# A change to a kernel

A Trainium2 kernel in Tile. Each change is traced through the code before it is run; then its result is given, and at the end why.

## The inputs

From the reference program:

~~~python
kernel_name = 'mk_seq_postln_d1_jaxref_r4_43dfb8'
~~~

The reference program's inputs, by name, type and shape:

~~~text
L0_attn_x: float32 [8, 1024, 256]
L0_attn_Wq: float32 [256, 1024]
L0_attn_bq: float32 [1024]
L0_attn_Wk: float32 [256, 1024]
L0_attn_bk: float32 [1024]
L0_attn_Wv: float32 [256, 1024]
L0_attn_bv: float32 [1024]
L0_attn_Wo: float32 [1024, 256]
L0_attn_bo: float32 [256]
L0_ffn_in_proj_w: float32 [768, 256]
L0_ffn_in_proj_b: float32 [768]
L0_ffn_out_proj_w: float32 [256, 256]
L0_ffn_out_proj_b: float32 [256]
L0_ffn_ln1_g: float32 [256]
L0_ffn_ln1_b: float32 [256]
L0_ffn_ln2_g: float32 [256]
L0_ffn_ln2_b: float32 [256]
L0_ffn_wg: float32 [256, 8]
L0_ffn_w1: float32 [8, 256, 1024]
L0_ffn_b1: float32 [8, 1024]
L0_ffn_w2: float32 [8, 1024, 256]
L0_ffn_b2: float32 [8, 256]
~~~

## The kernel

This version passes the check below. Parts that the changes do not touch are left out, as marked.

~~~python
from contextlib import ExitStack
import concourse.bass as bass
import concourse.tile as tile
from concourse import mybir
from concourse.masks import make_identity, make_upper_triangular
from concourse._compat import with_exitstack
FP = mybir.dt.float32
BF = mybir.dt.bfloat16
AF = mybir.ActivationFunctionType
ALU = mybir.AluOpType
AX = mybir.AxisListType
PSUM = bass.MemoryType.PSUM
P = 128
D = 256
DC = D // P
H1, C1 = 16, 64
HID = H1 * C1
L, N = 8, 1024
NT = L * N // P
NJ = N // P
E, FF = 8, 1024
FC = FF // P
CAP = L * N // E
EPS = 1e-5
MASKED = 1e30
@with_exitstack
def fused_kernel(ctx: ExitStack, tc: tile.TileContext, a: dict, out: bass.AP):
    nc = tc.nc
    const = ctx.enter_context(tc.tile_pool(name="const", bufs=1))
    small = ctx.enter_context(tc.tile_pool(name="small", bufs=4))
    ident = const.tile([P, P], FP, name="ident")
    make_identity(nc, ident)
    mhalf = const.tile([P, 1], FP, name="mhalf")
    nc.gpsimd.memset(mhalf, -0.5)
    dram = ctx.enter_context(tc.tile_pool(name="dram", bufs=1, space=bass.MemoryType.DRAM))
    x1_d = dram.tile([L * N, D], FP, name="x1_d")
    def norm_scalars(r):
        st = small.tile([P, 6], FP, name="st")
        nc.vector.bn_stats(out=st, in_=r)
        mv = small.tile([P, 2], FP, name="mv")
        nc.vector.bn_aggr(out=mv, in_=st)
        ve = small.tile([P, 1], FP, name="ve")
        nc.gpsimd.tensor_scalar(ve, mv[:, 1:2], EPS, None, ALU.add)
        rs = small.tile([P, 1], FP, name="rs")
        nc.gpsimd.tensor_tensor(rs, ve, mhalf, ALU.pow)
        return mv[:, 0:1], rs
    def normalise(o, r):
        mean, rs = norm_scalars(r)
        nc.vector.tensor_scalar(o, r, mean, rs, ALU.subtract, ALU.mult)
    phase_a(tc, a, ident, x1_d, norm_scalars)
    late = ctx.enter_context(tc.tile_pool(name="late", bufs=1))
    x1 = late.tile([P, NT, D], FP, name="x1")
    x1_v = x1_d.rearrange("(l j p) d -> p l j d", p=P, j=NJ)
    for j in range(NJ):
        nc.sync.dma_start(x1.rearrange("p (l j) d -> p l j d", j=NJ)[:, :, j, :], x1_v[:, :, j, :])
    y1 = late.tile([P, NT, D], FP, name="y1")
    w12 = late.tile([P, DC, E, D], FP, name="w12")
    b12 = late.tile([E, D], FP, name="b12")
    lg = late.tile([P, NT, E], FP, name="lg")
    phase_b(tc, a, ident, x1, y1, w12, b12, lg, normalise)
    phase_c(tc, a, ident, x1, y1, w12, b12, lg, normalise, out)
def phase_a(tc, a, ident, x1_d, norm_scalars):
    nc = tc.nc
    G = 4
    NR = 4
    with (
        tc.tile_pool(name="aw", bufs=1) as wp,
        tc.tile_pool(name="ax", bufs=2) as xp,
        tc.tile_pool(name="ae", bufs=8) as ep,
        tc.tile_pool(name="aone", bufs=1) as op,
        tc.tile_pool(name="apair", bufs=3, space=PSUM) as pq,
        tc.tile_pool(name="aps", bufs=1, space=PSUM) as pps,
        tc.manual_schedule(),
    ):
# ... lines 75 to 77 left out
        def load(t):
            xT = xp.tile([P, DC, P], FP, name="xT")
            nc.sync.dma_start(xT, xT_d[:, :, t * P : (t + 1) * P])
            xT_of[t] = xT
        load(0)
        w, bias = {}, {}
        for n in ("k", "v", "q"):
            w[n] = wp.tile([P, DC, HID], FP, name=f"w{n}")
            nc.sync.dma_start(w[n], a[f"W{n}"].rearrange("(c p) f -> p c f", p=P))
        for n in ("k", "q"):
            bias[n] = wp.tile([P, HID], FP, name=f"b{n}")
            nc.scalar.dma_start(bias[n], a[f"b{n}"].partition_broadcast(P))
        nc.vector.tensor_scalar(bias["q"], bias["q"], C1**-0.5, None, ALU.mult)
        bv = wp.tile([P, HID // P], FP, name="bv")
        nc.scalar.dma_start(bv, a["bv"].rearrange("(c p) -> p c", p=P), allow_slow_non_contiguous=True)
        wo = wp.tile([P, HID // P, D], FP, name="wo")
        nc.sync.dma_start(wo, a["Wo"].rearrange("(c p) d -> p c d", p=P))
        bo = wp.tile([P, D], FP, name="bo")
        nc.scalar.dma_start(bo, a["bo"].partition_broadcast(P))
        sel = wp.tile([P, 4, 32], BF, name="sel")
        late = wp.tile([P, 32], BF, name="late")
        scratch = ep.tile([P, 2, 512], FP, name="e")
# ... lines 100 to 108 left out
        HH = HID // 2
        lim = {}
        for n, big in (("hi", 3e38), ("lo", -3e38)):
            lim[n] = wp.tile([P, HH], FP, name=f"lim_{n}")
# ... lines 113 to 116 left out
        for i in range(2):
            R = wp.tile([P, 4, 8, C1], FP, name=f"R{i}")
            nc.vector.memset(R, 0.0)
            Rs.append(R)
            Lt = wp.tile([P, 16, 4, 32], FP, name=f"L{i}")
# ... lines 122 to 129 left out
            V = wp.tile([P, 2, H1, 4, 32], FP, name=f"V{i}")
# ... lines 131 to 134 left out
        nd = wp.tile([P, 2, HID], FP, name="nd")
        state = {}
        def proj_k(t, half):
            if half == 0:
                state["k", t] = xp.tile([P, HID], FP, name="k")
            k = state["k", t]
            cols = slice(half * 512, half * 512 + 512)
            ps = pps.tile([P, 512], FP, name="ps")
            for c in range(DC):
                nc.tensor.matmul(ps, xT_of[t][:, c, :], w["k"][:, c, cols], start=c == 0, stop=c == DC - 1)
            nc.vector.tensor_tensor(k[:, cols], ps, bias["k"][:, cols], ALU.add)
        def proj_v(t, half):
            if half == 0:
                state["vT", t] = op.tile([P, HID // P, P], FP, name="vT")
            vT = state["vT", t]
            ps = pps.tile([P, 512], FP, name="ps")
# ... lines 151 to 166 left out
        def spread_v(t, ww, part):
            src = state["vT", t].rearrange("p i (w u a b) -> p i w u a b", w=2, u=4, a=4)
            V = Vs[ww].rearrange("p j (i r) u (a b) -> p j i r u a b", r=2, a=4)
            for qd in (2 * part, 2 * part + 1):
                for aa in range(4):
                    nc.vector.tensor_copy(
                        V[32 * aa : 32 * aa + 32, qd % 2, :, qd // 2, :, aa, 0:4],
                        src[32 * qd : 32 * qd + 32, :, ww, :, aa, :],
                    )
        def proj_q(t, half):
            if half == 0:
                state["qm", t] = xp.tile([P, 2, HID], FP, name="qm")
            qm = state["qm", t]
            cols = slice(half * 512, half * 512 + 512)
            ps = pps.tile([P, 512], FP, name="ps")
            for c in range(DC):
                nc.tensor.matmul(ps, xT_of[t][:, c, :], w["q"][:, c, cols], start=c == 0, stop=c == DC - 1)
            nc.vector.scalar_tensor_tensor(
                qm[:, 0, cols], ps, C1**-0.5, bias["q"][:, cols], ALU.mult, ALU.add
            )
        def extrema(t, half):
            k = state["k", t]
            cols = slice(half * HH, half * HH + HH)
            hi = op.tile([P, HH], FP, name="hi")
            nc.vector.tensor_tensor_scan(hi, lim["hi"], k[:, cols], 0.0, ALU.min, ALU.max)
            lo = op.tile([P, HH], FP, name="lo")
            nc.vector.tensor_tensor_scan(lo, lim["lo"], k[:, cols], 0.0, ALU.max, ALU.min)
            state["hilo", t, half] = hi, lo
        def maxima(t, half):
            qm = state["qm", t]
            hi, lo = state["hilo", t, half]
            cols = slice(half * HH, half * HH + HH)
            nc.vector.tensor_tensor(hi, hi, qm[:, 0, cols], ALU.mult)
            nc.vector.tensor_tensor(lo, lo, qm[:, 0, cols], ALU.mult)
            nc.vector.tensor_tensor(qm[:, 1, cols], hi, lo, ALU.max)
        def build(t, r):
# ... lines 203 to 205 left out
            R = Rs[r % 2].rearrange("(x b s) c h i -> x b s c (h i)", b=4, s=2)
# ... lines 207 to 217 left out
        def scores(t, c, which):
            r = c // 2
            R, Lt = Rs[r % 2], Ls[r % 2]
            h0 = (c % 2) * G
            pair = [pq.tile([P, 2, 512], FP, name="pair") for _ in range(2)]
            bank = [pair[u // 2][:, u % 2, :] for u in range(4)]
            heads = range(2 * which, 2 * which + 2) if which < 2 else range(4)
            n = 64 if which < 2 else 32
            nb = 512 // n
            for u in range(4):
                pr = slice(32 * u, 32 * u + 32)
                nc.tensor.matmul(
                    bank[u].rearrange("p (n i) -> p n i", i=n)[:, :, 0:32],
                    sel[pr].rearrange("p a j -> p (a j)"),
                    late[pr, None, :].to_broadcast([32, nb, 32]),
                    start=True,
                    stop=False,
                    skip_group_check=True,
                )
            jb = 0 if which < 2 else 1
            for x, h in enumerate(heads):
                for u in range(4):
                    pr = slice(32 * u, 32 * u + 32)
                    nc.tensor.matmul(
                        bank[u][:, x * 4 * n : (x + 1) * 4 * n].rearrange("p (b i) -> p b i", i=n),
                        Lt[pr, 2 * (h0 + h) + jb].rearrange("p a j -> p (a j)"),
                        R[pr, :, h0 + h, 64 - n :],
                        start=False,
                        stop=x == len(heads) - 1,
                        skip_group_check=True,
                    )
            es = []
            for i in range(2):
                e = ep.tile([P, 2, 512], FP, name="e")
                nc.scalar.activation(e, pair[i], AF.Exp)
                es.append(e)
            state["e", t, c, which] = es
        def sums(t, c, which):
            ww = c // 4
            h0 = (c % 4) * G
            ps = pps.tile([P, 512], FP, name="sum")
# ... lines 259 to 280 left out
            if which == 0:
                state["S", t, c] = xp.tile([P, 4, G, C1], FP, name="S")
            S = state["S", t, c]
# ... lines 284 to 295 left out
        def divide(t, part):
            if part == 0:
                state["att", t] = op.tile([P, HID], FP, name="att")
            att = state["att", t]
            cols = slice(part * 256, part * 256 + 256)
            nc.vector.reciprocal(att[:, cols], nd[:, 1, cols])
            nc.vector.tensor_tensor(att[:, cols], att[:, cols], nd[:, 0, cols], ALU.mult)
        def store(t):
            nc.sync.dma_start(x1_d[t * P : (t + 1) * P, :], state["x1o", t])
        def turn(t, half):
            if half == 0:
                state["attT", t] = op.tile([P, HID // P, P], FP, name="attT")
            att, attT = state["att", t], state["attT", t]
            ps = pps.tile([P, 512], FP, name="ps")
            for i in range(4):
                c = 4 * half + i
                nc.tensor.transpose(ps[:, i * P : (i + 1) * P], att[:, c * P : (c + 1) * P], ident)
            nc.scalar.copy(attT[:, 4 * half : 4 * half + 4, :], ps)
        def residual(t):
            xr = xp.tile([P, D], FP, name="xr")
            nc.sync.dma_start(xr, x_d[:, t, :])
            state["xr", t] = xr
        def residual_bias(t):
            xr = state["xr", t]
            nc.vector.tensor_tensor(xr, xr, bo, ALU.add)
        def output(t, half):
            attT = state["attT", t]
            if half == 0:
                state["po", t] = pps.tile([P, 512], FP, name="ps")
            ps = state["po", t]
            for c in range(4 * half, 4 * half + 4):
                nc.tensor.matmul(
                    ps[:, :D], attT[:, c, :], wo[:, c, :], start=c == 0, stop=c == HID // P - 1
                )
            if half == 1:
                r = op.tile([P, D], FP, name="r")
                nc.vector.tensor_tensor(r, ps[:, :D], state["xr", t], ALU.add)
                state["r", t] = r, norm_scalars(r)
        def normal(t):
            r, (mean, rs) = state["r", t]
            o = xp.tile([P, D], FP, name="x1o")
            nc.vector.tensor_scalar(o, r, mean, rs, ALU.subtract, ALU.mult)
            state["x1o", t] = o
        between = {
            0: ("+", proj_k, 0), 1: ("+", proj_k, 1), 2: ("+", proj_q, 0), 3: ("+", proj_q, 1),
            4: ("+", proj_v, 0), 5: ("+", proj_v, 1), 6: ("-", output, 0), 7: ("-", output, 1),
        }
        after = {4: ("-", turn, 0), 5: ("-", turn, 1)}
        fill_a = {
            0: [("", spread_v, 1, 0)],
            2: [("--", normal)],
            1: [("-", divide, 2)],
            3: [("+", extrema, 0)],
            4: [("+", maxima, 0), ("-", residual)],
            5: [("+", maxima, 1), ("-", residual_bias)],
            6: [("+", spread_v, 0, 0)],
            7: [("", divide, 0)],
# ... lines 353 to 359 left out
        }
        def side(t, job):
            if job is None:
                return
            which, fn, *args = job
            tt = t + {"+": 1, "": 0, "-": -1, "--": -2}[which]
            if 0 <= tt < NT:
                fn(tt, *args)
# ... lines 368 to 371 left out
        for half in range(2):
# ... lines 373 to 379 left out
        before = None
        for t in range(NT + 1):
            live, more = t < NT, t + 1 < NT
            for c in range(8):
# ... lines 384 to 407 left out
                side(t, after.get(c))
        normal(NT - 1)
        store(NT - 1)
def phase_b(tc, a, ident, x1, y1, w12, b12, lg, normalise):
    nc = tc.nc
    HW = 64
    B = P // L
    with (
        tc.tile_pool(name="bw", bufs=1) as wp,
        tc.tile_pool(name="bbig", bufs=1) as bp,
        tc.tile_pool(name="bwork", bufs=2) as kp,
        tc.tile_pool(name="bexp", bufs=2) as ep,
        tc.tile_pool(name="bp2", bufs=2, space=PSUM) as p2,
        tc.tile_pool(name="bp1", bufs=2, space=PSUM) as p1,
    ):
        wi = wp.tile([P, DC, 3 * D], FP, name="wi")
        nc.sync.dma_start(wi, a["in_wT"].rearrange("(c p) f -> p c f", p=P))
        bqk = wp.tile([P, 4], FP, name="bqk")
        nc.sync.dma_start(bqk, a["in_b_qk"].rearrange("(c p) -> p c", p=P))
        nc.vector.tensor_scalar(bqk[:, 0:2], bqk[:, 0:2], HW**-0.5, None, ALU.mult)
        wout = wp.tile([P, DC, D], FP, name="wout")
        nc.sync.dma_start(wout, a["out_wT"].rearrange("(c p) f -> p c f", p=P))
        rows = {}
        for n in ("in_b_v", "out_b", "ln1_g", "ln1_b"):
            rows[n] = wp.tile([P, D], FP, name=f"row_{n}")
            nc.scalar.dma_start(rows[n], a[n].partition_broadcast(P))
        wg = wp.tile([P, DC, E], FP, name="wg")
        nc.sync.dma_start(wg, a["wg"].rearrange("(c p) e -> p c e", p=P))
        nc.sync.dma_start(b12, a["b2"])
        b1r = wp.tile([P, FC, E], FP, name="b1r")
        nc.sync.dma_start(b1r, a["b1T"].rearrange("(c p) e -> p c e", p=P))
        b1z = wp.tile([P, FC, E, E], FP, name="b1z")
        nc.gpsimd.memset(b1z, 0.0)
        nc.vector.tensor_copy(
            b1z.rearrange("p c e f -> p c (e f)")[:, :, 0 : E * E : E + 1], b1r
        )
        rep = wp.tile([B, P], FP, name="rep")
        nc.vector.tensor_copy(
            rep.rearrange("p (l n) -> p l n", n=B),
            ident[0:B, None, 0:B].to_broadcast([B, L, B]),
        )
        mask = wp.tile([P, P], FP, name="mask")
        pm = p2.tile([P, 512], FP, name="ps")
        nc.tensor.matmul(pm[:, :P], rep, rep, start=True, stop=True)
        nc.vector.tensor_scalar(mask, pm[:, :P], -1.0, MASKED, ALU.add, ALU.mult)
        def expert(e):
            pw = [p1.tile([P, 512], FP, name=f"sc{d}") for d in range(DC)]
            for piece in range(4):
                f0 = piece * 2 * P
                w1 = ep.tile([P, 2, D], FP, name="w1")
                nc.sync.dma_start(
                    w1, a["w1T"][e, f0 : f0 + 2 * P, :].rearrange("(c p) d -> p c d", p=P)
                )
                w2 = ep.tile([P, 2, D], FP, name="w2")
                nc.sync.dma_start(
                    w2, a["w2"][e, f0 : f0 + 2 * P, :].rearrange("(c p) d -> p c d", p=P)
                )
                for i in range(2):
                    fc = piece * 2 + i
                    for d in range(DC):
                        nc.tensor.matmul(
                            pw[d][:, :D],
                            w1[:, i, d * P : (d + 1) * P],
                            w2[:, i, :],
                            start=fc == 0,
                            stop=fc == FC - 1,
                        )
                    pbi = p2.tile([P, 512], FP, name="ps")
                    nc.tensor.matmul(pbi[0:E, :D], b1z[:, fc, e, :], w2[:, i, :], start=True, stop=True)
                    nc.vector.tensor_tensor(b12, pbi[0:E, :D], b12, ALU.add)
            for d in range(DC):
                nc.scalar.copy(w12[:, d, e, :], pw[d][:, :D])
        def block(c, i, qc, kc, x1T, oT):
            cols = slice(i * P, (i + 1) * P)
            pv = p2.tile([P, 512], FP, name="ps")
            for d in range(DC):
                nc.tensor.matmul(
                    pv[:, :P],
                    x1T[:, d, cols],
                    wi[:, d, 2 * D + c * P : 2 * D + (c + 1) * P],
                    start=d == 0,
                    stop=d == DC - 1,
                )
            v = kp.tile([P, P], FP, name="v")
            nc.vector.tensor_tensor(v, pv[:, :P], rows["in_b_v"][:, c * P : (c + 1) * P], ALU.add)
            s = kp.tile([P, 2, P], FP, name="s")
            for h in range(2):
                pr = slice(h * HW, (h + 1) * HW)
                pss = p1.tile([P, 512], FP, name=f"sc{h}")
                nc.tensor.matmul(
                    pss[:, :P], qc[pr, cols], kc[pr, cols], start=True, stop=True
                )
                nc.vector.tensor_tensor(s[:, h, :], pss[:, :P], mask, ALU.add)
            mx = kp.tile([P, 2], FP, name="mx")
            nc.vector.tensor_reduce(mx, s, AX.X, ALU.max)
            nc.vector.tensor_tensor(s, s, mx[:, :, None].to_broadcast([P, 2, P]), ALU.subtract)
            nc.scalar.activation(s, s, AF.Exp)
            sm = kp.tile([P, 2], FP, name="sm")
            nc.vector.tensor_reduce(sm, s, AX.X, ALU.add)
            nc.vector.reciprocal(sm, sm)
            nc.vector.tensor_tensor(s, s, sm[:, :, None].to_broadcast([P, 2, P]), ALU.mult)
            pt = p2.tile([P, 512], FP, name="ps")
            for h in range(2):
                nc.tensor.transpose(pt[:, h * P : (h + 1) * P], s[:, h, :], ident)
            sT = kp.tile([P, 2 * P], FP, name="sT")
            nc.scalar.copy(sT, pt[:, : 2 * P])
            po = p2.tile([P, 512], FP, name="po")
            nc.tensor.matmul(po[:, : 2 * P], v, sT, start=True, stop=True)
            for h in range(2):
                pr = slice(h * HW, (h + 1) * HW)
                nc.scalar.copy(
                    oT[pr, c, :, i * B : (i + 1) * B],
                    po[pr, h * P : (h + 1) * P].rearrange("p (l n) -> p l n", n=B),
                )
        def finish(j, l, oT):
            t = l * NJ + j
            xb = kp.tile([P, D], FP, name="xb")
            nc.gpsimd.tensor_tensor(xb, x1[:, t, :], rows["out_b"], ALU.add)
            ps = p2.tile([P, 512], FP, name="ps")
            for c in range(DC):
                nc.tensor.matmul(
                    ps[:, :D], oT[:, c, l, :], wout[:, c, :], start=c == 0, stop=c == DC - 1
                )
            r = kp.tile([P, D], FP, name="r")
            nc.vector.tensor_tensor(r, ps[:, :D], xb, ALU.add)
            y = y1[:, t, :]
            normalise(y, r)
            nc.gpsimd.tensor_tensor(y, y, rows["ln1_g"], ALU.mult)
            nc.gpsimd.tensor_tensor(y, y, rows["ln1_b"], ALU.add)
            pt = p2.tile([P, 512], FP, name="ps")
            for c in range(DC):
                nc.tensor.transpose(pt[:, c * P : (c + 1) * P], y[:, c * P : (c + 1) * P], ident)
            yT = kp.tile([P, D], FP, name="yT")
            nc.scalar.copy(yT, pt[:, :D])
            pl = p2.tile([P, 512], FP, name="po")
            for c in range(DC):
                nc.tensor.matmul(
                    pl[:, :E], yT[:, c * P : (c + 1) * P], wg[:, c, :], start=c == 0, stop=c == DC - 1
                )
            nc.vector.tensor_copy(lg[:, t, :], pl[:, :E])
        for j in range(NJ):
            x1T = bp.tile([P, DC, N], FP, name="x1T")
            x1T5 = x1T.rearrange("p c (b l n) -> p c b l n", l=L, n=B)
            for l0 in range(0, L, 2):
                pt = p2.tile([P, 512], FP, name="ps")
                for l in range(2):
                    for c in range(DC):
                        n = 2 * l + c
                        nc.tensor.transpose(
                            pt[:, n * P : (n + 1) * P],
                            x1[:, (l0 + l) * NJ + j, c * P : (c + 1) * P],
                            ident,
                        )
                for l in range(2):
                    nc.scalar.copy(
                        x1T5[:, :, :, l0 + l, :],
                        pt[:, l * D : (l + 1) * D].rearrange("p (c b n) -> p c b n", c=DC, n=B),
                    )
            oT = bp.tile([P, DC, L, P], FP, name="oT")
            for c in range(DC):
                qc = bp.tile([P, N], FP, name="qc")
                kc = bp.tile([P, N], FP, name="kc")
                for which, dst, scale in ((0, qc, HW**-0.5), (1, kc, 1.0)):
                    ch = which * DC + c
                    for half in range(2):
                        cols = slice(half * 512, half * 512 + 512)
                        ps = p2.tile([P, 512], FP, name="ps")
                        for d in range(DC):
                            nc.tensor.matmul(
                                ps,
                                wi[:, d, ch * P : (ch + 1) * P],
                                x1T[:, d, cols],
                                start=d == 0,
                                stop=d == DC - 1,
                            )
                        nc.scalar.activation(
                            dst[:, cols],
                            ps,
                            AF.Identity,
                            bias=bqk[:, ch : ch + 1],
                            scale=scale,
                        )
                for i in range(P // B):
                    block(c, i, qc, kc, x1T, oT)
            expert(j)
            for l in range(L):
                finish(j, l, oT)
def phase_c(tc, a, ident, x1, y1, w12, b12, lg, normalise, out):
    nc = tc.nc
    with (
        tc.tile_pool(name="cone", bufs=1) as op,
        tc.tile_pool(name="cwork", bufs=3) as kp,
        tc.tile_pool(name="cp", bufs=4, space=PSUM) as pp,
        tc.tile_pool(name="cps", bufs=2, space=PSUM) as p2,
    ):
        rows = {}
        for n in ("ln2_g", "ln2_b"):
            rows[n] = op.tile([P, D], FP, name=f"row_{n}")
            nc.scalar.dma_start(rows[n], a[n].partition_broadcast(P))
        ones = op.tile([P, P], FP, name="ones")
        nc.gpsimd.memset(ones, 1.0)
        before = op.tile([P, P], FP, name="before")
        make_upper_triangular(nc, before, val=1.0, diag=False)
        rank = op.tile([P, E], FP, name="rank")
        for e in range(E):
            nc.gpsimd.memset(rank[:, e : e + 1], float(E - e))
        ALL = [P, NT, E]
        def over_experts(v):
            return v[:, :, None].to_broadcast(ALL)
        red = op.tile([P, NT], FP, name="red")
# ... lines 618 to 623 left out
        gate = op.tile([P, NT], FP, name="gate")
        nc.vector.tensor_reduce(gate, lg, AX.X, ALU.max)
        rank_all = rank[:, None, :].to_broadcast(ALL)
        hot = op.tile(ALL, FP, name="hot")
# ... lines 628 to 631 left out
        p_in = pp.tile([P, 512], FP, name="ps")
        nc.tensor.matmul(p_in, before, hot, start=True, stop=True)
        p_tot = pp.tile([P, 512], FP, name="ps")
        nc.tensor.matmul(p_tot, ones, hot, start=True, stop=True)
        tot = op.tile(ALL, FP, name="tot")
        nc.vector.tensor_copy(tot, p_tot)
        run = [op.tile(ALL, FP, name=f"run{i}") for i in range(2)]
# ... lines 639 to 647 left out
        nc.vector.tensor_scalar(loc, loc, float(CAP), None, ALU.is_lt)
        nc.vector.tensor_tensor(loc, loc, hot, ALU.mult)
        wgt = op.tile(ALL, FP, name="wgt")
        nc.vector.tensor_tensor(wgt, loc, over_experts(gate), ALU.mult)
        out_d = out.rearrange("(t p) d -> p t d", p=P)
        for t in range(NT):
            y = y1[:, t, :]
            pt = p2.tile([P, 512], FP, name="pt")
            for c in range(DC):
                nc.tensor.transpose(pt[:, c * P : (c + 1) * P], y[:, c * P : (c + 1) * P], ident)
            nc.tensor.transpose(pt[0:E, D : D + P], wgt[:, t, :], ident)
            yT = kp.tile([P, D], FP, name="yT")
            nc.scalar.copy(yT, pt[:, :D])
            wT = kp.tile([E, P], FP, name="wT")
            nc.scalar.copy(wT, pt[0:E, D : D + P])
            pb = p2.tile([P, 512], FP, name="pb")
            nc.tensor.matmul(pb[:, :D], wT, b12, start=True, stop=True)
            acc = kp.tile([P, D], FP, name="acc")
            nc.vector.tensor_tensor(acc, pb[:, :D], y, ALU.add)
            for e in range(0, E, 2):
                ps = pp.tile([P, 512], FP, name="ps")
# ... lines 669 to 680 left out
            y2 = kp.tile([P, D], FP, name="y2")
            normalise(y2, acc)
            nc.gpsimd.tensor_tensor(y2, y2, rows["ln2_g"], ALU.mult)
            nc.gpsimd.tensor_tensor(y2, y2, rows["ln2_b"], ALU.add)
            nc.gpsimd.tensor_tensor(y2, y2, x1[:, t, :], ALU.add)
            o = kp.tile([P, D], FP, name="o")
            normalise(o, y2)
            nc.sync.dma_start(out_d[:, t, :], o)
def kernel(**inputs):
    import numpy as np
    import concourse.bacc as bacc
    from concourse.bass_utils import run_bass_kernel_spmd as run
    v = {n: np.asarray(x) for n, x in inputs.items()}
    at = {n[len("L0_attn_") :]: x for n, x in v.items() if n.startswith("L0_attn_")}
# ... lines 695 to 717 left out
    aps = {
        n[len("in_") :]: nc.dram_tensor(n, w.shape, mybir.dt.from_np(w.dtype), kind="ExternalInput").ap()
        for n, w in arrays.items()
    }
    out = nc.dram_tensor("out", (L * N, D), FP, kind="ExternalOutput").ap()
# ... lines 723 to 727 left out
~~~

## The check

Each version is built for the chip and then run in the instruction-level simulator with its race detector on. The run must end, and the outputs must be finite and agree with the reference within bounds. A version can fail by a data race, a semaphore race, a deadlock, NaN or inf, wrong values, a read of memory that it has not written, or a refusal by the build. The simulator fills memory that was never written with NaN and refuses most reads of bytes that still belong to an earlier tile. Tile gives a tile its slot at its first write; tiles of one tag take their slots in the order in which the code first writes them, while other ready work may be reordered; a deadlock over slots is found when the kernel is built.

## Change 1, to the kernel above

~~~diff
--- before.py
+++ after.py
@@ -34,6 +34,7 @@
     nc.gpsimd.memset(mhalf, -0.5)
     dram = ctx.enter_context(tc.tile_pool(name="dram", bufs=1, space=bass.MemoryType.DRAM))
     x1_d = dram.tile([L * N, D], FP, name="x1_d")
+    y1_d = dram.tile([L * N, D], FP, name="y1_d")
     def norm_scalars(r):
         st = small.tile([P, 6], FP, name="st")
         nc.vector.bn_stats(out=st, in_=r)
@@ -49,16 +50,11 @@
         nc.vector.tensor_scalar(o, r, mean, rs, ALU.subtract, ALU.mult)
     phase_a(tc, a, ident, x1_d, norm_scalars)
     late = ctx.enter_context(tc.tile_pool(name="late", bufs=1))
-    x1 = late.tile([P, NT, D], FP, name="x1")
-    x1_v = x1_d.rearrange("(l j p) d -> p l j d", p=P, j=NJ)
-    for j in range(NJ):
-        nc.sync.dma_start(x1.rearrange("p (l j) d -> p l j d", j=NJ)[:, :, j, :], x1_v[:, :, j, :])
-    y1 = late.tile([P, NT, D], FP, name="y1")
     w12 = late.tile([P, DC, E, D], FP, name="w12")
     b12 = late.tile([E, D], FP, name="b12")
     lg = late.tile([P, NT, E], FP, name="lg")
-    phase_b(tc, a, ident, x1, y1, w12, b12, lg, normalise)
-    phase_c(tc, a, ident, x1, y1, w12, b12, lg, normalise, out)
+    phase_b(tc, a, ident, x1_d, y1_d, w12, b12, lg, norm_scalars)
+    phase_c(tc, a, ident, x1_d, y1_d, w12, b12, lg, normalise, out)
 def phase_a(tc, a, ident, x1_d, norm_scalars):
     nc = tc.nc
     G = 4
@@ -343,10 +339,10 @@
         after = {4: ("-", turn, 0), 5: ("-", turn, 1)}
         fill_a = {
             0: [("", spread_v, 1, 0)],
-            2: [("--", normal)],
+            2: [("--", normal), ("-", residual)],
             1: [("-", divide, 2)],
             3: [("+", extrema, 0)],
-            4: [("+", maxima, 0), ("-", residual)],
+            4: [("+", maxima, 0)],
             5: [("+", maxima, 1), ("-", residual_bias)],
             6: [("+", spread_v, 0, 0)],
             7: [("", divide, 0)],
@@ -408,29 +404,31 @@
                 side(t, after.get(c))
         normal(NT - 1)
         store(NT - 1)
-def phase_b(tc, a, ident, x1, y1, w12, b12, lg, normalise):
+def phase_b(tc, a, ident, x1_d, y1_d, w12, b12, lg, norm_scalars):
     nc = tc.nc
     HW = 64
     B = P // L
+    NB = P // B
     with (
         tc.tile_pool(name="bw", bufs=1) as wp,
-        tc.tile_pool(name="bbig", bufs=1) as bp,
+        tc.tile_pool(name="bgroup", bufs=2) as gp,
+        tc.tile_pool(name="bx", bufs=3) as xp,
         tc.tile_pool(name="bwork", bufs=2) as kp,
-        tc.tile_pool(name="bexp", bufs=2) as ep,
-        tc.tile_pool(name="bp2", bufs=2, space=PSUM) as p2,
-        tc.tile_pool(name="bp1", bufs=2, space=PSUM) as p1,
+        tc.tile_pool(name="bps", bufs=1, space=PSUM) as p1,
+        tc.tile_pool(name="bfill", bufs=2, space=PSUM) as pf,
+        tc.manual_schedule(),
     ):
         wi = wp.tile([P, DC, 3 * D], FP, name="wi")
-        nc.sync.dma_start(wi, a["in_wT"].rearrange("(c p) f -> p c f", p=P))
+        nc.scalar.dma_start(wi, a["in_wT"].rearrange("(c p) f -> p c f", p=P))
         bqk = wp.tile([P, 4], FP, name="bqk")
-        nc.sync.dma_start(bqk, a["in_b_qk"].rearrange("(c p) -> p c", p=P))
+        nc.scalar.dma_start(bqk, a["in_b_qk"].rearrange("(c p) -> p c", p=P))
         nc.vector.tensor_scalar(bqk[:, 0:2], bqk[:, 0:2], HW**-0.5, None, ALU.mult)
-        wout = wp.tile([P, DC, D], FP, name="wout")
-        nc.sync.dma_start(wout, a["out_wT"].rearrange("(c p) f -> p c f", p=P))
         rows = {}
         for n in ("in_b_v", "out_b", "ln1_g", "ln1_b"):
             rows[n] = wp.tile([P, D], FP, name=f"row_{n}")
             nc.scalar.dma_start(rows[n], a[n].partition_broadcast(P))
+        wout = wp.tile([P, DC, D], FP, name="wout")
+        nc.sync.dma_start(wout, a["out_wT"].rearrange("(c p) f -> p c f", p=P))
         wg = wp.tile([P, DC, E], FP, name="wg")
         nc.sync.dma_start(wg, a["wg"].rearrange("(c p) e -> p c e", p=P))
         nc.sync.dma_start(b12, a["b2"])
@@ -438,161 +436,307 @@
         nc.sync.dma_start(b1r, a["b1T"].rearrange("(c p) e -> p c e", p=P))
         b1z = wp.tile([P, FC, E, E], FP, name="b1z")
         nc.gpsimd.memset(b1z, 0.0)
-        nc.vector.tensor_copy(
-            b1z.rearrange("p c e f -> p c (e f)")[:, :, 0 : E * E : E + 1], b1r
-        )
-        rep = wp.tile([B, P], FP, name="rep")
-        nc.vector.tensor_copy(
-            rep.rearrange("p (l n) -> p l n", n=B),
-            ident[0:B, None, 0:B].to_broadcast([B, L, B]),
-        )
-        mask = wp.tile([P, P], FP, name="mask")
-        pm = p2.tile([P, 512], FP, name="ps")
-        nc.tensor.matmul(pm[:, :P], rep, rep, start=True, stop=True)
-        nc.vector.tensor_scalar(mask, pm[:, :P], -1.0, MASKED, ALU.add, ALU.mult)
-        def expert(e):
-            pw = [p1.tile([P, 512], FP, name=f"sc{d}") for d in range(DC)]
-            for piece in range(4):
-                f0 = piece * 2 * P
-                w1 = ep.tile([P, 2, D], FP, name="w1")
-                nc.sync.dma_start(
-                    w1, a["w1T"][e, f0 : f0 + 2 * P, :].rearrange("(c p) d -> p c d", p=P)
+        nc.gpsimd.tensor_copy(b1z.rearrange("p c e f -> p c (e f)")[:, :, 0 : E * E : E + 1], b1r)
+        rep = wp.tile([P, L, B], BF, name="rep")
+        other = wp.tile([P, L, B], BF, name="other")
+        nc.vector.memset(rep, 0.0)
+        nc.vector.memset(other, 0.0)
+        for h in range(2):
+            r = slice(h * HW, h * HW + B)
+            nc.vector.tensor_copy(rep[r], ident[r, None, r].to_broadcast([B, L, B]))
+            nc.vector.tensor_scalar(other[r], rep[r], -1.0, MASKED, ALU.add, ALU.mult)
+        pb = p1.tile([E, D], FP, name="pb")
+        G = {}
+        x1_v = x1_d.rearrange("(l j p) d -> j p l d", p=P, j=NJ)
+        y1_v = y1_d.rearrange("(l j p) d -> j p l d", p=P, j=NJ)
+        def load_x(j):
+            G["x", j] = xp.tile([P, L, D], FP, name="x")
+            nc.sync.dma_start(G["x", j], x1_v[j])
+        def turn_x(j, l0):
+            if l0 == 0:
+                G["xT", j] = wp.tile([P, DC, NB, L, B], FP, name="xT")
+                G["qk", j] = gp.tile([P, DC, 2, N], FP, name="qk")
+                G["v", j] = gp.tile([P, NB, D], FP, name="v")
+            ps = pf.tile([P, 512], FP, name="fill")
+            for l in range(2):
+                for c in range(DC):
+                    n = 2 * l + c
+                    nc.tensor.transpose(
+                        ps[:, n * P : (n + 1) * P], G["x", j][:, l0 + l, c * P : (c + 1) * P], ident
+                    )
+            for l in range(2):
+                nc.vector.tensor_copy(
+                    G["xT", j][:, :, :, l0 + l, :],
+                    ps[:, l * D : (l + 1) * D].rearrange("p (c b n) -> p c b n", c=DC, n=B),
                 )
-                w2 = ep.tile([P, 2, D], FP, name="w2")
-                nc.sync.dma_start(
-                    w2, a["w2"][e, f0 : f0 + 2 * P, :].rearrange("(c p) d -> p c d", p=P)
-                )
-                for i in range(2):
-                    fc = piece * 2 + i
-                    for d in range(DC):
-                        nc.tensor.matmul(
-                            pw[d][:, :D],
-                            w1[:, i, d * P : (d + 1) * P],
-                            w2[:, i, :],
-                            start=fc == 0,
-                            stop=fc == FC - 1,
-                        )
-                    pbi = p2.tile([P, 512], FP, name="ps")
-                    nc.tensor.matmul(pbi[0:E, :D], b1z[:, fc, e, :], w2[:, i, :], start=True, stop=True)
-                    nc.vector.tensor_tensor(b12, pbi[0:E, :D], b12, ALU.add)
-            for d in range(DC):
-                nc.scalar.copy(w12[:, d, e, :], pw[d][:, :D])
-        def block(c, i, qc, kc, x1T, oT):
-            cols = slice(i * P, (i + 1) * P)
-            pv = p2.tile([P, 512], FP, name="ps")
+        def project_qk(j, c, which, half):
+            xT = G["xT", j].rearrange("p c b l n -> p c (b l n)")
+            cols = slice(half * 512, half * 512 + 512)
+            ch = which * DC + c
+            ps = pf.tile([P, 512], FP, name="fill")
             for d in range(DC):
                 nc.tensor.matmul(
-                    pv[:, :P],
-                    x1T[:, d, cols],
-                    wi[:, d, 2 * D + c * P : 2 * D + (c + 1) * P],
-                    start=d == 0,
-                    stop=d == DC - 1,
+                    ps, wi[:, d, ch * P : (ch + 1) * P], xT[:, d, cols], start=d == 0, stop=d == DC - 1
                 )
-            v = kp.tile([P, P], FP, name="v")
-            nc.vector.tensor_tensor(v, pv[:, :P], rows["in_b_v"][:, c * P : (c + 1) * P], ALU.add)
-            s = kp.tile([P, 2, P], FP, name="s")
+            nc.scalar.activation(
+                G["qk", j][:, c, which, cols],
+                ps,
+                AF.Identity,
+                bias=bqk[:, ch : ch + 1],
+                scale=1.0 if which else HW**-0.5,
+            )
+        def project_v(j, b0):
+            xT = G["xT", j].rearrange("p c b l n -> p c b (l n)")
+            ps = pf.tile([P, 512], FP, name="fill")
+            for b in range(2):
+                for d in range(DC):
+                    nc.tensor.matmul(
+                        ps[:, b * D : (b + 1) * D],
+                        xT[:, d, b0 + b, :],
+                        wi[:, d, 2 * D :],
+                        start=d == 0,
+                        stop=d == DC - 1,
+                    )
+            nc.vector.tensor_tensor(
+                G["v", j][:, b0 : b0 + 2, :],
+                ps.rearrange("p (b d) -> p b d", b=2),
+                rows["in_b_v"][:, None, :].to_broadcast([P, 2, D]),
+                ALU.add,
+            )
+        def scores(j, c, ib):
+            qk = G["qk", j]
+            sc = p1.tile([P, 2, 512], FP, name="sc")
+            prs = [slice(h * HW, (h + 1) * HW) for h in range(2)]
             for h in range(2):
-                pr = slice(h * HW, (h + 1) * HW)
-                pss = p1.tile([P, 512], FP, name=f"sc{h}")
                 nc.tensor.matmul(
-                    pss[:, :P], qc[pr, cols], kc[pr, cols], start=True, stop=True
+                    sc[:, h, :].rearrange("p (b k) -> p b k", b=4),
+                    rep[prs[h]].rearrange("p l n -> p (l n)"),
+                    other[prs[h]].rearrange("p l n -> p (l n)")[:, None, :].to_broadcast([HW, 4, P]),
+                    start=True,
+                    stop=False,
+                    skip_group_check=True,
                 )
-                nc.vector.tensor_tensor(s[:, h, :], pss[:, :P], mask, ALU.add)
-            mx = kp.tile([P, 2], FP, name="mx")
-            nc.vector.tensor_reduce(mx, s, AX.X, ALU.max)
-            nc.vector.tensor_tensor(s, s, mx[:, :, None].to_broadcast([P, 2, P]), ALU.subtract)
-            nc.scalar.activation(s, s, AF.Exp)
-            sm = kp.tile([P, 2], FP, name="sm")
-            nc.vector.tensor_reduce(sm, s, AX.X, ALU.add)
+            for b in range(4):
+                cols = slice((4 * ib + b) * P, (4 * ib + b + 1) * P)
+                for h in range(2):
+                    nc.tensor.matmul(
+                        sc[:, h, b * P : (b + 1) * P],
+                        qk[prs[h], c, 0, cols],
+                        qk[prs[h], c, 1, cols],
+                        start=False,
+                        stop=b == 3,
+                        skip_group_check=True,
+                    )
+            mx = kp.tile([P, 8], FP, name="mx")
+            nc.vector.tensor_reduce(mx, sc.rearrange("p h (b k) -> p (h b) k", b=4), AX.X, ALU.max)
+            nc.vector.tensor_scalar(mx, mx, -1.0, None, ALU.mult)
+            s = kp.tile([P, 8, P], FP, name="s")
+            sm = kp.tile([P, 8], FP, name="sm")
+            return sc, mx, s, sm
+        def weights(state, half):
+            sc, mx, s, sm = state
+            for g in range(4 * half, 4 * half + 4):
+                nc.scalar.activation(
+                    s[:, g, :],
+                    sc[:, g // 4, (g % 4) * P : (g % 4 + 1) * P],
+                    AF.Exp,
+                    bias=mx[:, g : g + 1],
+                    accum_out=sm[:, g : g + 1],
+                )
+        def normed(state):
+            sc, mx, s, sm = state
             nc.vector.reciprocal(sm, sm)
-            nc.vector.tensor_tensor(s, s, sm[:, :, None].to_broadcast([P, 2, P]), ALU.mult)
-            pt = p2.tile([P, 512], FP, name="ps")
-            for h in range(2):
-                nc.tensor.transpose(pt[:, h * P : (h + 1) * P], s[:, h, :], ident)
-            sT = kp.tile([P, 2 * P], FP, name="sT")
-            nc.scalar.copy(sT, pt[:, : 2 * P])
-            po = p2.tile([P, 512], FP, name="po")
-            nc.tensor.matmul(po[:, : 2 * P], v, sT, start=True, stop=True)
-            for h in range(2):
-                pr = slice(h * HW, (h + 1) * HW)
-                nc.scalar.copy(
-                    oT[pr, c, :, i * B : (i + 1) * B],
-                    po[pr, h * P : (h + 1) * P].rearrange("p (l n) -> p l n", n=B),
+            nc.vector.tensor_tensor(s, s, sm[:, :, None].to_broadcast([P, 8, P]), ALU.mult)
+        def turn_s(state):
+            s = state[2]
+            pt = p1.tile([P, 2, 512], FP, name="pt")
+            for g in range(8):
+                nc.tensor.transpose(pt[:, g // 4, (g % 4) * P : (g % 4 + 1) * P], s[:, g, :], ident)
+            sT = kp.tile([P, 8, P], FP, name="sT")
+            nc.scalar.copy(sT, pt)
+            return sT
+        def weighted(j, c, ib, sT):
+            if c == 0 and ib == 0:
+                G["oT", j] = gp.tile([P, DC, L, P], FP, name="oT")
+            ps = pf.tile([P, 512], FP, name="fill")
+            for b in range(4):
+                for h in range(2):
+                    ch = (2 * c + h) * HW
+                    nc.tensor.matmul(
+                        ps[h * HW : (h + 1) * HW, b * P : (b + 1) * P],
+                        G["v", j][:, 4 * ib + b, ch : ch + HW],
+                        sT[:, 4 * h + b, :],
+                        start=True,
+                        stop=True,
+                        skip_group_check=True,
+                    )
+            nc.scalar.copy(
+                G["oT", j][:, c, :, 64 * ib : 64 * ib + 64].rearrange("p l (b n) -> p b l n", n=B),
+                ps.rearrange("p (b l n) -> p b l n", b=4, n=B),
+            )
+        def residual(j, l0):
+            xb = kp.tile([P, 2, D], FP, name="xb")
+            nc.gpsimd.tensor_tensor(
+                xb, G["x", j][:, l0 : l0 + 2, :], rows["out_b"][:, None, :].to_broadcast([P, 2, D]), ALU.add
+            )
+            return xb
+        def output(j, l0):
+            xb = residual(j, l0)
+            ps = pf.tile([P, 512], FP, name="fill")
+            for l in range(2):
+                for c in range(DC):
+                    nc.tensor.matmul(
+                        ps[:, l * D : (l + 1) * D],
+                        G["oT", j][:, c, l0 + l, :],
+                        wout[:, c, :],
+                        start=c == 0,
+                        stop=c == DC - 1,
+                    )
+            r = kp.tile([P, 2, D], FP, name="r")
+            nc.vector.tensor_tensor(r, ps.rearrange("p (l d) -> p l d", l=2), xb, ALU.add)
+            G["r", j, l0] = r, [norm_scalars(r[:, l, :]) for l in range(2)]
+        def normal(j, l0):
+            r, sc = G["r", j, l0]
+            y = kp.tile([P, 2, D], FP, name="y")
+            G["y", j, l0] = y
+            for l in range(2):
+                nc.vector.tensor_scalar(y[:, l, :], r[:, l, :], sc[l][0], sc[l][1], ALU.subtract, ALU.mult)
+            for n, op in (("ln1_g", ALU.mult), ("ln1_b", ALU.add)):
+                nc.gpsimd.tensor_tensor(y, y, rows[n][:, None, :].to_broadcast([P, 2, D]), op)
+            nc.sync.dma_start(y1_v[j][:, l0 : l0 + 2, :], y)
+        def turn_y(j, l0):
+            y = G["y", j, l0]
+            ps = pf.tile([P, 512], FP, name="fill")
+            for l in range(2):
+                for c in range(DC):
+                    n = 2 * l + c
+                    nc.tensor.transpose(
+                        ps[:, n * P : (n + 1) * P], y[:, l, c * P : (c + 1) * P], ident
+                    )
+            yT = kp.tile([P, 4, P], FP, name="yT")
+            nc.scalar.copy(yT, ps)
+            G["yT", j, l0] = yT
+        def logits(j, l0):
+            yT = G["yT", j, l0]
+            ps = pf.tile([P, 512], FP, name="fill")
+            for l in range(2):
+                for c in range(DC):
+                    nc.tensor.matmul(
+                        ps[:, l * E : (l + 1) * E],
+                        yT[:, 2 * l + c, :],
+                        wg[:, c, :],
+                        start=c == 0,
+                        stop=c == DC - 1,
+                    )
+            nc.vector.tensor_copy(lg.rearrange("p (l j) e -> p l j e", j=NJ)[:, l0 : l0 + 2, j, :], ps[:, : 2 * E].rearrange("p (l e) -> p l e", l=2))
+        def load_expert(e, piece):
+            f0 = piece * 2 * P
+            w1 = kp.tile([P, 2, D], FP, name="w1")
+            nc.sync.dma_start(w1, a["w1T"][e, f0 : f0 + 2 * P, :].rearrange("(c p) d -> p c d", p=P))
+            w2 = kp.tile([P, 2, D], FP, name="w2")
+            nc.sync.dma_start(w2, a["w2"][e, f0 : f0 + 2 * P, :].rearrange("(c p) d -> p c d", p=P))
+            G["we", e, piece] = w1, w2
+        def expert(e, piece):
+            w1, w2 = G["we", e, piece]
+            if piece == 0:
+                G["pw", e] = p1.tile([P, 512], FP, name="pw")
+            pw = G["pw", e]
+            for i in range(2):
+                fc = piece * 2 + i
+                for d in range(DC):
+                    nc.tensor.matmul(
+                        pw[:, d * D : (d + 1) * D],
+                        w1[:, i, d * P : (d + 1) * P],
+                        w2[:, i, :],
+                        start=fc == 0 and d == 0,
+                        stop=fc == FC - 1,
+                        skip_group_check=True,
+                    )
+                nc.tensor.matmul(
+                    pb,
+                    b1z[:, fc, e, :],
+                    w2[:, i, :],
+                    start=e == 0 and fc == 0,
+                    stop=e == E - 1 and fc == FC - 1,
+                    skip_group_check=True,
                 )
-        def finish(j, l, oT):
-            t = l * NJ + j
-            xb = kp.tile([P, D], FP, name="xb")
-            nc.gpsimd.tensor_tensor(xb, x1[:, t, :], rows["out_b"], ALU.add)
-            ps = p2.tile([P, 512], FP, name="ps")
-            for c in range(DC):
-                nc.tensor.matmul(
-                    ps[:, :D], oT[:, c, l, :], wout[:, c, :], start=c == 0, stop=c == DC - 1
-                )
-            r = kp.tile([P, D], FP, name="r")
-            nc.vector.tensor_tensor(r, ps[:, :D], xb, ALU.add)
-            y = y1[:, t, :]
-            normalise(y, r)
-            nc.gpsimd.tensor_tensor(y, y, rows["ln1_g"], ALU.mult)
-            nc.gpsimd.tensor_tensor(y, y, rows["ln1_b"], ALU.add)
-            pt = p2.tile([P, 512], FP, name="ps")
-            for c in range(DC):
-                nc.tensor.transpose(pt[:, c * P : (c + 1) * P], y[:, c * P : (c + 1) * P], ident)
-            yT = kp.tile([P, D], FP, name="yT")
-            nc.scalar.copy(yT, pt[:, :D])
-            pl = p2.tile([P, 512], FP, name="po")
-            for c in range(DC):
-                nc.tensor.matmul(
-                    pl[:, :E], yT[:, c * P : (c + 1) * P], wg[:, c, :], start=c == 0, stop=c == DC - 1
-                )
-            nc.vector.tensor_copy(lg[:, t, :], pl[:, :E])
-        for j in range(NJ):
-            x1T = bp.tile([P, DC, N], FP, name="x1T")
-            x1T5 = x1T.rearrange("p c (b l n) -> p c b l n", l=L, n=B)
-            for l0 in range(0, L, 2):
-                pt = p2.tile([P, 512], FP, name="ps")
-                for l in range(2):
-                    for c in range(DC):
-                        n = 2 * l + c
-                        nc.tensor.transpose(
-                            pt[:, n * P : (n + 1) * P],
-                            x1[:, (l0 + l) * NJ + j, c * P : (c + 1) * P],
-                            ident,
-                        )
-                for l in range(2):
-                    nc.scalar.copy(
-                        x1T5[:, :, :, l0 + l, :],
-                        pt[:, l * D : (l + 1) * D].rearrange("p (c b n) -> p c b n", c=DC, n=B),
-                    )
-            oT = bp.tile([P, DC, L, P], FP, name="oT")
-            for c in range(DC):
-                qc = bp.tile([P, N], FP, name="qc")
-                kc = bp.tile([P, N], FP, name="kc")
-                for which, dst, scale in ((0, qc, HW**-0.5), (1, kc, 1.0)):
-                    ch = which * DC + c
-                    for half in range(2):
-                        cols = slice(half * 512, half * 512 + 512)
-                        ps = p2.tile([P, 512], FP, name="ps")
-                        for d in range(DC):
-                            nc.tensor.matmul(
-                                ps,
-                                wi[:, d, ch * P : (ch + 1) * P],
-                                x1T[:, d, cols],
-                                start=d == 0,
-                                stop=d == DC - 1,
-                            )
-                        nc.scalar.activation(
-                            dst[:, cols],
-                            ps,
-                            AF.Identity,
-                            bias=bqk[:, ch : ch + 1],
-                            scale=scale,
-                        )
-                for i in range(P // B):
-                    block(c, i, qc, kc, x1T, oT)
-            expert(j)
-            for l in range(L):
-                finish(j, l, oT)
-def phase_c(tc, a, ident, x1, y1, w12, b12, lg, normalise, out):
+            if piece == 3:
+                nc.scalar.copy(w12[:, :, e, :], pw.rearrange("p (c d) -> p c d", c=DC))
+                if e == E - 1:
+                    nc.vector.tensor_tensor(b12, pb, b12, ALU.add)
+        def fills(j):
+            o = [[], [], [], []]
+            nxt, prv = j + 1, j - 1
+            N = nxt < NJ
+            O = prv >= 0
+            X = 0 <= j < NJ
+            def put(part, ok, fn, *args):
+                if ok:
+                    o[part].append((fn, *args))
+            put(0, O, output, prv, 0)
+            put(0, N, turn_x, nxt, 0)
+            put(0, N, turn_x, nxt, 2)
+            put(0, O, output, prv, 2)
+            put(0, O, normal, prv, 0)
+            put(0, N, turn_x, nxt, 4)
+            put(0, N, turn_x, nxt, 6)
+            put(0, X, expert, j, 0)
+            put(0, N, project_qk, nxt, 0, 0, 0)
+            put(1, O, normal, prv, 2)
+            put(1, O, turn_y, prv, 0)
+            put(1, O, output, prv, 4)
+            put(1, N, project_qk, nxt, 0, 0, 1)
+            put(1, O, logits, prv, 0)
+            put(1, O, normal, prv, 4)
+            put(1, O, turn_y, prv, 2)
+            put(1, X, expert, j, 1)
+            put(1, N, project_v, nxt, 0)
+            put(1, O, logits, prv, 2)
+            put(1, N, project_qk, nxt, 0, 1, 0)
+            put(2, O, turn_y, prv, 4)
+            put(2, O, output, prv, 6)
+            put(2, N, project_qk, nxt, 0, 1, 1)
+            put(2, O, logits, prv, 4)
+            put(2, O, normal, prv, 6)
+            put(2, X, expert, j, 2)
+            put(2, N, project_v, nxt, 2)
+            put(2, N, project_qk, nxt, 1, 0, 0)
+            put(2, N, project_v, nxt, 4)
+            put(3, O, turn_y, prv, 6)
+            put(3, N, project_qk, nxt, 1, 0, 1)
+            put(3, N, project_v, nxt, 6)
+            put(3, O, logits, prv, 6)
+            put(3, X, expert, j, 3)
+            put(3, N, project_qk, nxt, 1, 1, 0)
+            put(3, N, project_qk, nxt, 1, 1, 1)
+            return o
+        for j in range(-1, NJ + 1):
+            if j + 2 < NJ:
+                for n in ((0, 1) if j < 0 else (j + 2,)):
+                    load_x(n)
+            parts = fills(j)
+            for n in range(4):
+                work = list(parts[n])
+                def some(k):
+                    for _ in range(k):
+                        if work:
+                            fn, *args = work.pop(0)
+                            fn(*args)
+                if 0 <= j < NJ:
+                    load_expert(j, n)
+                    c, ib = divmod(n, 2)
+                    st = scores(j, c, ib)
+                    some(1)
+                    weights(st, 0)
+                    some(1)
+                    weights(st, 1)
+                    normed(st)
+                    some(3)
+                    sT = turn_s(st)
+                    some(1)
+                    weighted(j, c, ib, sT)
+                some(len(work))
+def phase_c(tc, a, ident, x1_d, y1_d, w12, b12, lg, normalise, out):
     nc = tc.nc
     with (
         tc.tile_pool(name="cone", bufs=1) as op,
@@ -651,7 +795,10 @@
         nc.vector.tensor_tensor(wgt, loc, over_experts(gate), ALU.mult)
         out_d = out.rearrange("(t p) d -> p t d", p=P)
         for t in range(NT):
-            y = y1[:, t, :]
+            y = kp.tile([P, D], FP, name="y")
+            nc.sync.dma_start(y, y1_d[t * P : (t + 1) * P, :])
+            x1 = kp.tile([P, D], FP, name="x1")
+            nc.sync.dma_start(x1, x1_d[t * P : (t + 1) * P, :])
             pt = p2.tile([P, 512], FP, name="pt")
             for c in range(DC):
                 nc.tensor.transpose(pt[:, c * P : (c + 1) * P], y[:, c * P : (c + 1) * P], ident)
@@ -682,7 +829,7 @@
             normalise(y2, acc)
             nc.gpsimd.tensor_tensor(y2, y2, rows["ln2_g"], ALU.mult)
             nc.gpsimd.tensor_tensor(y2, y2, rows["ln2_b"], ALU.add)
-            nc.gpsimd.tensor_tensor(y2, y2, x1[:, t, :], ALU.add)
+            nc.gpsimd.tensor_tensor(y2, y2, x1, ALU.add)
             o = kp.tile([P, D], FP, name="o")
             normalise(o, y2)
             nc.sync.dma_start(out_d[:, t, :], o)
~~~

### Trace

1. Hunks in order.
 - `fused_kernel`: DRAM tile `y1_d` is added. Resident `x1` and `y1` and the eight loads of `x1` go. Phases B and C take DRAM tiles.
 - Phase A: `residual` moves from slot 4 to slot 2 (tag `xr`, two slots).
 - `phase_b` pools: `bgroup` 2, `bx` 3, `bwork` 2, PSUM `bps` 1 and `bfill` 2, and `tc.manual_schedule()`.
 - Phase B set-up: constants move to other queues, bf16 `rep` and `other` hold the mask, `pb` lasts the whole phase.
 - Phase B body: split into `load_x`, `turn_x`, `project_*`, `scores`, `weights`, `turn_s`, `weighted`, `output`, `normal`, `turn_y`, `logits`, `expert`, ordered by the loop and `fills(j)` for j from -1 to 8.
 - `phase_c`: `y` and `x1` are loaded per t into `cwork`.

2. Phase A: is `xr` ready and free? At iteration t, `residual(t-1)` at c=2 writes `xr`, and `residual_bias(t-1)` at c=5 reads it. The previous holder of that slot is `xr(t-3)`, last read by `output(t-3, 1)` at iteration t-2, which is earlier. This closes.

3. PSUM banks in phase B: `pb` 1, `sc` 2, `pt` 2, `pw` 1, `fill` 2. The sum is 8, exactly what exists.

4. SBUF per partition: `late` is 16384+1024+2048. `bw` is about 23.4 KiB, with `xT` at 8192. `bgroup` is 2*(16384+8192+8192)=65536. `bx` is 3*8192=24576. `bwork` is about 2*20.5 KiB. The total is near 175 KiB against about 208 KiB usable, so there is room.

5. Mask seed: `rep[r]` is an identity block repeated over l, at rows 0:16 and 64:80, and zero elsewhere. `other[r]` is 0 where n agrees and -1e30 elsewhere. The product over 64 rows is `other[n(q), k]`, the old mask. The seed has `start=True` over all 512 columns of its bank, and the four score matmuls have `start=False`, so they add. Heads 0 and 1 are different row tiles but write `sc[:, 0]` and `sc[:, 1]`, different banks.

6. `pw`: could d=1 add onto stale data? `start=fc == 0 and d == 0` clears the bits of the whole bank, which the Trainium skill's PSUM page describes as a zero region of 2 KiB by the written quadrants. Columns 256:512 then find clear bits and overwrite. `pb` starts only at e=0, fc=0 and sits alone in its bank. In `weighted`, the outputs start at partitions 0 and 64 with K=128; these are column tiles of one row range, and each column range is complete after one matmul.

7. Shapes: `nc.scalar.copy(sT, pt)` pairs [128,8,128] with [128,2,512]. The unchanged `turn` already pairs [128,4,128] with [128,512], and both sides here are contiguous with 1024 elements. The copy into `oT` has free dims 4, 8, 16 on both sides. `N = nxt < NJ` is local to `fills`, so `turn_x` still sees 1024.

8. Work tiles: does any tag hold more live tiles than slots? `qk`, `v` and `oT` each have j and one neighbour alive, with two slots. `xT(j+1)` is first written after the last projection from `xT(j)`. `mv` and `rs`: outputs 0 and 2 hold four, then `normal(prv, 0)` frees two before `output(prv, 4)`; four slots suffice. `y(4)` follows `turn_y(prv, 0)` in the code and `y(6)` follows `turn_y(prv, 2)`. `w1` and `w2` are loaded for piece n and used within piece n.

9. Tag `x`, three slots. Trips: j=-1 loads x(0) and x(1); j=0 loads x(2). At j=1 the first statement is `load_x(3)`, before `fills(1)` runs. Are three slots enough? Within iteration 1, `output(0, 0..6)` calls `residual`, which reads `G["x", 0]`. `turn_x(2, ·)` reads x(2), and x(1) is needed by `output(1, ·)` in iteration 2. So x(0), x(1), x(2) and x(3) are wanted together: four tiles, three slots. x(3) must take the slot of x(0), whose last reader is `residual(0, 6)`, put in part 2 of iteration 1, after the load.

10. Could the load merely be late? On the SP queue, `load_x(3)` is followed by `load_expert(1, 0)` and by the stores of `y`. On TensorE, `expert(1, 0)` is in part 0 and needs `w1` and `w2` of `load_expert(1, 0)`. `output(0, 4)` is in part 1, behind it on TensorE.

11. Could GpSimd reach `residual(0, 6)` regardless? It has no TensorE input of its own, but before it on GpSimd stand the `ln1_g` and `ln1_b` operations of `normal(0, 4)`. They need `r(4)`, hence the matmuls of `output(0, 4)`. The circle is: `load_x(3)` waits for `residual(0, 6)`, behind `normal(0, 4)`, which waits for `output(0, 4)`, behind `expert(1, 0)`, which waits for `load_expert(1, 0)`, behind `load_x(3)`. A second arc exists: `y(4)` needs the slot of `y(0)`, whose store is also queued on SP behind that load.

12. Could reordering break the circle? A scheduler free to send `load_expert(1, 0)` ahead would escape it. Phase B now opens with `tc.manual_schedule()`, and its work is interleaved by hand, so the written order per engine is what the printed code asks for. How this mode treats a blocked first write is not printed. That is the remaining doubt.

13. Last trips: j=5 loads x(7) while x(4) is still due in iteration 5, the same circle. For j=6 and beyond nothing is loaded. Iteration 1 meets it first.

14. Phase C: `y` and `x1` are written by DMA from `y1_d` and `x1_d` before use. Every row of `y1_d` is stored by `normal` over prv 0..7 and l0 0..6, and tile dependencies order the reads.

15. Weighing: arithmetic, banks, space and bits all close. The `x` tag needs four slots where `bx` gives three, and in written order the wait cannot be met from j=1 on. The forecast is a deadlock over slots, probably reported by the build; escape depends only on the scheduler moving the load.

Verdict before the run: it deadlocks (chance of passing: 12 in 100).

### Result

The version deadlocked.

~~~text
DeadlockException: Deadlock detected!
Tile x_70162 (needed by I-70163, InstDMACopy from kernel.py::454) is waiting for a slot of tag 'x' (without tag= or offset=, a tile's tag is its name) of pool 'bx' (bufs=3); all of that tag's slots are held by x_69751, x_69753, x_69842.
If the tiles on a line above must be live at the same time, raise bufs= for their tag or give some of them another tag.
  line 870, in kernel: with tile.TileContext(nc) as tc:
~~~

## Trying a fix

Steps 9 to 11 found this: x_70162 is x(3), and x_69751, x_69753 and x_69842 are x(0), x(1) and x(2), filling `bufs=3` of pool `bx`. A repair must supply a fourth slot; that keeps the early `load_x(j + 2)`.

~~~diff
--- before.py
+++ after.py
@@ -413,5 +413,5 @@
         tc.tile_pool(name="bw", bufs=1) as wp,
         tc.tile_pool(name="bgroup", bufs=2) as gp,
-        tc.tile_pool(name="bx", bufs=3) as xp,
+        tc.tile_pool(name="bx", bufs=4) as xp,
         tc.tile_pool(name="bwork", bufs=2) as kp,
         tc.tile_pool(name="bps", bufs=1, space=PSUM) as p1,
~~~

With four slots, x(j+2) takes the slot of x(j-2), whose last reader, `residual(j-2, 6)`, stands in iteration j-1, before the load. The other tags close in written order. The pool grows by 8192 bytes per partition, to 32768, and the total of about 183 KiB stays below about 208 KiB. The deadlock ended the build, so values, races and phase C have not yet been run; that is the main risk. Chance of passing: 86 in 100.

The patched version passed the check.

The run confirms that four `x` slots end the deadlock; no chip ran it. This cures the fault, keeps the early load and costs 8192 bytes per partition. "A repair must supply a fourth slot" is false: issuing `load_x(j + 2)` after part 2, behind `residual(j-1, 6)`, would keep three. "about 183 KiB" is also false: the pools of step 4 come to 182240 bytes, about 178 KiB.

## Why change 1 failed

The rule comes from how Tile gives out slots: a tile gets its slot at its first write, which waits for every reader of the tile that held it. Under a hand-written schedule, that wait can end only if nothing those readers need is queued behind the write. Before the change `x1` was one resident tile that never rotated. The build stops while instructions are being ordered, so no program exists and nothing reaches a chip.

The trace in hindsight. Step 9 decided it, and steps 10 and 11 gave the circle.

Step 4 is false in three sums. "about 23.4 KiB" for `bw` is 23392 bytes, 22.8 KiB. "about 2*20.5 KiB" for `bwork` is 2*20544 bytes, 2*20.1 KiB. "near 175 KiB" is 174048 bytes for the pools it lists, about 170 KiB. The conclusion that there is room stands.

Step 12 left open how `tc.manual_schedule()` treats a blocked first write; the result settles that no reordering rescued this load. The second arc in step 11, the `y(0)` store behind the load on SP, is part of the same fault. In the patched version the load still precedes that store, but x(3) takes a slot that no tile has held, and each later load waits only for readers issued in earlier iterations.

To carry over. When a resident tensor becomes a rotating prefetch under a hand-written schedule, find the readers of the tile whose slot each load takes, and check that each is issued before the load, or that neither it nor anything it needs is queued behind that load.
